# A change to a kernel

A Trainium2 kernel in raw Bass. Each change is traced through the code before it is run; then its result is given, and at the end why.

## The inputs

The reference program's inputs, by name, type and shape:

~~~text
x: float32 [64, 128, 256]
ctx_1024: float32 [64, 128, 256]
L0_xattn_W_q: float32 [256, 256]
L0_xattn_b_q: float32 [256]
L0_xattn_W_k: float32 [256, 256]
L0_xattn_b_k: float32 [256]
L0_xattn_W_v: float32 [256, 256]
L0_xattn_b_v: float32 [256]
L0_xattn_W_out: float32 [256, 256]
L0_xattn_b_out: float32 [256]
L0_ffn_W1: float32 [8, 256, 1024]
L0_ffn_b1: float32 [8, 1024]
L0_ffn_W2: float32 [8, 512, 256]
L0_ffn_b2: float32 [8, 256]
L0_ffn_Wr: float32 [256, 8]
L0_ffn_br: float32 [8]
~~~

## The kernel

This version passes the check below. Parts that the changes do not touch are left out, as marked.

~~~python
from contextlib import ExitStack
import concourse.bass as bass
from concourse import mybir
F32 = mybir.dt.float32
F32R = mybir.dt.float32r
BF16 = mybir.dt.bfloat16
I32 = mybir.dt.int32
U32 = mybir.dt.uint32
ALU = mybir.AluOpType
ACT = mybir.ActivationFunctionType
AX_X = mybir.AxisListType.X
P = 128
D = 256
KC = D // P
H = 16
DH = D // H
E = 8
TOPK = 2
F = 512
FC = F // P
EPS = 1e-5
SCALE = DH ** -0.5
GB = 4
LB = 8
HC = 4
NCH = H // HC
ROW = 272
TOK, GATE = D, D + 1
EB = 2 * P
ET = EB // P
C_ID, C_TRI, C_ONE, C_I8, C_BASE, C_THR, C_BLK, C_T8, C_P, C_PAR, C_END = 0, 128, 256, 384, 392, 400, 464, 608, 672, 673, 675
C_BQ, C_BK, C_BV, C_WR, C_ALL = 675, 677, 679, 681, 700
DT = 32
LG, RK = D, D + 32
def sizes(NB):
    T = NB * P
    REG = T + EB
    NBLK = (T * TOPK + E * (EB - 1)) // EB
    return T, REG, NBLK
def moe_layer(nc, x, ctxT, wqT, wkT, wvT, woT, bo, w1, b1, w2, b2, br, cst, out):
    NB = x.shape[0]
    T, REG, NBLK = sizes(NB)
    NI = NB // LB
    assert NB % LB == 0 and NI >= 3
    xs = nc.dram_tensor("routed_rows", (E * REG + EB, ROW), F32, kind="Internal").ap()
    outer = ExitStack()
    with outer:
        def sem(name):
            return outer.enter_context(nc.semaphore(name))
        bank = [outer.enter_context(nc.psum_tensor(f"bank{i}", [P, 512], F32)) for i in range(8)]
        consts = outer.enter_context(nc.sbuf_tensor("consts", [P, C_ALL], F32))
        cm = outer.enter_context(nc.sbuf_tensor("routed_before", [P, GB + 1, E], BF16))
        ones_bf = outer.enter_context(nc.sbuf_tensor("ones_bf", [P, P], BF16))
# ... lines 54 to 59 left out
def attention(nc, sem, bank, consts, ident, ones_bf, cm, s_const, s_carry, NB, NI, REG, xs,
              x, ctxT, wqT, wkT, wvT, woT, bo, br, cst, out):
    def real(t):
        return 0 <= t < NB
    def count(t, per=1, done=None):
        return t * per + (per if done is None else done)
    def groups(t, per=1):
        return (t // GB + 1) * per
    def pairs(t, per=1):
        return (t // 2 + 1) * per
    with ExitStack() as ctx:
        def sb(name, shape, dt):
            return ctx.enter_context(nc.sbuf_tensor(name, shape, dt))
        w_in = sb("w_in", [P, 4, KC, D], F32)
# ... lines 74 to 76 left out
        bob = sb("bo_rows", [P, D], F32)
# ... lines 78 to 87 left out
        st1 = sb("ln1_stats", [P, 2, 6], F32)
# ... lines 89 to 104 left out
        ct = sb("ctx_by_token", [P, NCH, P // DT, DT], F32)
# ... lines 106 to 136 left out
        tokf = sb("token_f", [P, LB], F32)
        s_w = sem("weights_loaded"); s_wh = sem("weights_hi"); s_wl = sem("weights_lo"); s_set = sem("setup_done"); s_bvr = sem("bv_columns"); s_wn = [sem(f"weight{n}_loaded") for n in range(4)]; s_bvo = sem("bv_projected"); s_bo = sem("bo_complete"); s_bke = sem("bk_masked")
        s_ldx = [sem(f"x_loaded{i}") for i in range(LB)]
        s_ldc = [sem(f"ctx_loaded{i}") for i in range(2)]; s_chi = sem("ctx_hi_part"); s_clo = sem("ctx_lo_part")
        s_ldr = [sem(f"xres_loaded{i}") for i in range(2)]
        s_st1 = sem("ln1_stats_done"); s_pr1 = sem("ln1_rstd_parts"); s_pr2 = sem("ln2_rstd_parts"); s_mv1 = sem("ln1_mv_done"); s_ve1 = sem("ln1_ve_done")
        s_rs1 = sem("ln1_rstd_done"); s_xn = sem("ln1_done")
        s_xT = sem("xT_done"); s_xh = sem("xT_hi_done"); s_xl = sem("xT_lo_done")
        s_qk = sem("qk_proj_done"); s_ev = sem("qk_copied")
        s_vm = sem("v_proj_done"); s_v = sem("v_done")
        s_s = sem("scores_done"); s_mx = sem("max_done"); s_nmh = sem("max_hi_done"); s_nm = sem("minus_max_done")
        s_mt = sem("max_T_done"); s_mT = sem("max_T_copied"); s_mrow = [sem(f"max_rows_loaded{i}") for i in range(2)]
# ... lines 149 to 155 left out
        s_top = sem("top_vals_done"); s_ix = sem("top_idx_done"); s_ixf = sem("top_idx_f_done"); s_oh = sem("onehot_done")
        s_mask = sem("mask_done"); s_gd = sem("gate_diff_done"); s_ge = sem("gate_exp_done")
        s_gden = sem("gate_den_done"); s_g1 = sem("gate1_done"); s_g2 = sem("gate2_done"); s_gg = sem("gates_oh_done")
        s_rk = sem("rank_done"); s_tp = sem("rank_read"); s_dsel = sem("dest_sel_done"); s_dstf = sem("dest_f_done")
        s_route = sem("routing_done"); s_zero = sem("v_zeroed"); s_zro = sem("zeros_set"); s_ones = sem("ones_set"); s_sc = sem("rows_scattered"); s_free = sem("row_buffers_free")
        block = ctx.enter_context(nc.Block())
        def run(before, slot):
            before()
            for t in range(NB + GB + 2):
                slot(t)
        @block.sync
        def _(sp):
            def load_x(t):
                if real(t - LB):
                    sp.wait_ge(s_xn, count(t - LB))
                sp.dma_start(x_in[:, t % LB, :], x[t]).then_inc(s_ldx[t % LB], 16)
            def load_c(g):
                if g >= 2:
                    sp.wait_ge(s_clo, KC * (g - 1))
                sp.dma_start(c_in[:, g % 2], ctxT[g]).then_inc(s_ldc[g % 2], 16)
            def before():
                for t in range(2):
                    load_x(t)
                sp.dma_start(consts[:], cst).then_inc(s_const, 16)
                for t in range(2, 4):
                    load_x(t)
                load_c(0)
                for t in range(4, LB):
                    load_x(t)
                load_c(1)
                for dst, b in ((bob, bo), (brb, br)):
                    sp.dma_start(dst[:], b.rearrange("(o n) -> o n", o=1).to_broadcast([P, b.shape[0]])).then_inc(s_w, 16)
                for t in range(LB, LB + 6):
                    load_x(t)
                load_c(2)
            def slot(t):
                if real(t - 3):
                    sp.wait_ge(s_x2, count(t - 3))
                    sp.dma_start(out[(t - 3) * P:(t - 2) * P, :], x2[:, (t - 3) % 2, :]).then_inc(s_x2d[(t - 3) % 2], 16)
                if real(t - 1):
                    if real(t - 3):
                        sp.wait_ge(s_xb, count(t - 3))
                    sp.dma_start(xres[:, (t - 1) % 2, :], x[t - 1]).then_inc(s_ldr[(t - 1) % 2], 16)
                if real(t + 14):
                    load_x(t + 14)
                if t % GB == 0 and real(t + 3 * GB):
                    load_c(t // GB + 3)
                if real(t):
                    sp.wait_ge(s_mT, count(t))
                    for part in range(2):
                        sp.dma_start(nmr[part:part + 97:32, t % 2, :],
                                     nmT[H * part:H * (part + 1), t % 2, :]).then_inc(s_mrow[t % 2], 16)
# ... lines 208 to 211 left out
        def _(pe):
            mm = nc.tensor.matmul
            def split3(dst, a_hi, a_lo, b_hi, b_lo):
                n = len(a_hi)
                for c in range(n):
                    mm(dst, a_hi[c], b_hi[c], start=(c == 0), stop=False)
                    mm(dst, a_hi[c], b_lo[c], start=False, stop=False)
                    last = mm(dst, a_lo[c], b_hi[c], start=False, stop=(c == n - 1))
                return last
            def to_T(t, bk):
                pe.wait_ge(s_xn, count(t))
                for c in range(KC):
                    last = nc.tensor.transpose(bk[:, c * P:(c + 1) * P], xn[:, t % LB, c * P:(c + 1) * P], ident)
                last.then_inc(s_xT, 1)
            def qk_proj(g, o, bk):
                par = g % 2
                if o == 0:
                    pe.wait_ge(s_xl, GB * (g + 1))
                if o == 2:
                    pe.wait_ge(s_clo, KC * (g + 1))
                w, c0, src = (0 if o < 2 else 1), (o % 2) * P, (0 if o < 2 else KC)
                split3(bk[:, :],
                       [w_hi[:, w, c, c0:c0 + P] for c in range(KC)], [w_lo[:, w, c, c0:c0 + P] for c in range(KC)],
                       [t_hi[:, par, src + c, :] for c in range(KC)], [t_lo[:, par, src + c, :] for c in range(KC)]
                       ).then_inc(s_qk, 1)
            def v_proj(t, bk):
                q, par = t % GB, (t // GB) % 2
                pe.wait_ge(s_clo, KC * (t // GB + 1))
                sl = slice(q * P, (q + 1) * P)
                split3(bk[:, 0:D],
                       [t_hi[:, par, KC + c, sl] for c in range(KC)], [t_lo[:, par, KC + c, sl] for c in range(KC)],
                       [w_hi[:, 2, c, :] for c in range(KC)], [w_lo[:, 2, c, :] for c in range(KC)]
                       ).then_inc(s_vm, 1)
            def scores(t):
                g, par, sl = t // GB, (t // GB) % 2, slice((t % GB) * P, (t % GB + 1) * P)
                q_T = (qT0[:, g % 3, sl], qT1[:, g % 2, sl])
                if t % GB == 0:
                    pe.wait_ge(s_ev, GB * (t // GB + 1))
                if real(t - 2):
                    pe.wait_ge(s_exp, count(t - 2, NCH))
                for c in range(KC):
                    for b in range(NCH):
                        rows = slice(32 * b, 32 * (b + 1))
                        last = mm(bank[b][:, c * 2 * P:(c + 1) * 2 * P].rearrange("p (e n) -> p e n", e=2),
                                  q_T[c][rows, :], kT[rows, par, c, :, sl], start=True, stop=True)
                        if c == KC - 1:
                            last.then_inc(s_s, 1)
            def scores_T(t):
                g, par, sl = t // GB, (t // GB) % 2, slice((t % GB) * P, (t % GB + 1) * P)
                q_T = (qT0[:, g % 3, sl], qT1[:, g % 2, sl])
                pe.wait_ge(s_mrow[t % 2], pairs(t, 32))
                if real(t + 1):
                    pe.wait_ge(s_mx, count(t + 1, NCH))
                else:
                    pe.wait_ge(s_exp, count(t - 1, NCH))
                for b in range(NCH):
                    mm(bank[b][:, :], ones_bf[32 * b:32 * b + 2, :], nmr[32 * b:32 * b + 2, t % 2, :], start=True, stop=False)
                for r in range(HC):
                    c, e = r // 2, r % 2
                    for b in range(NCH):
                        rows = slice(32 * b, 32 * (b + 1))
                        last = mm(bank[b][:, r * P:(r + 1) * P], kT[rows, par, c, e, sl], q_T[c][rows, :],
                                  start=False, stop=(r == HC - 1))
                        if r == HC - 1:
                            last.then_inc(s_st, 1)
            def pv(t, b):
                pe.wait_ge(s_exp, count(t, NCH, b + 1))
                if b == 0:
                    pe.wait_ge(s_v, count(t))
                    if real(t - 1):
                        pe.wait_ge(s_ct, count(t - 1))
                    if real(t - 3):
                        pe.wait_ge(s_lgt, count(t - 3))
                    if t % GB == 0 and real(t - 8):
                        pe.wait_ge(s_tp, groups(t - 8))
                for r in range(HC):
                    last = mm(bank[4][32 * r:32 * r + 32, b * P:(b + 1) * P], va[:, t % LB, HC * b + r, :],
                              pT[:, b, r * P:(r + 1) * P], start=True, stop=True)
                last.then_inc(s_pv, 1)
            def before():
                pe.wait_ge(s_const, 16)
                for q in range(GB):
                    to_T(q, bank[q])
                pe.wait_ge(s_wl, 2)
                for o in range(4):
                    qk_proj(0, o, bank[4 + o])
                for q in range(GB):
                    pe.wait_ge(s_xl, q + 1)
                    to_T(GB + q, bank[q])
                pe.wait_ge(s_wl, 4)
                for q in range(GB):
                    pe.wait_ge(s_ev, q + 1)
                    v_proj(q, bank[4 + q])
                pe.wait_ge(s_bvr, 1)
                pe.wait_ge(s_v, 2)
                for c in range(KC):
                    last = mm(bank[5][:, 0:D], ct[:, c].rearrange("p t m -> p (t m)"), w_in[:, 3, c, :],
                              start=(c == 0), stop=(c == KC - 1))
                last.then_inc(s_bvo, 1)
                pe.wait_ge(s_set, 1)
                pe.wait_ge(s_ones, 1)
                pe.wait_ge(s_v, GB)
                pe.wait_ge(s_xl, LB)
                to_T(LB, bank[6])
            def slot(t):
                q, g = t % GB, t // GB + 1
                if real(t):
                    scores(t)
                if real(GB * g):
                    if real(t - 1):
                        pe.wait_ge(s_mT, count(t - 1))
                    else:
                        pe.wait_ge(s_bo, 1)
                    qk_proj(g, q, bank[5])
                if real(t - 4):
                    pe.wait_ge(s_n2, count(t - 4))
                    pe.wait_ge(s_ct, min(t - 1, NB))
                    if not real(t - 2):
                        pe.wait_ge(s_lgt, count(t - 5))
                        if q == 2 and real(t - 10):
                            pe.wait_ge(s_tp, groups(t - 10))
                    for c in range(KC):
                        last = nc.tensor.transpose(bank[4][:, c * P:(c + 1) * P],
                                                   xr[:, (t - 4) % LB, c * P:(c + 1) * P], ident)
                    last.then_inc(s_t3, 1)
                if real(t - 3):
                    pe.wait_ge(s_cl, count(t - 3))
                    pe.wait_ge(s_v, min(t + 4, NB))
                    split3(bank[7][:, 0:D], [ch[:, c, :] for c in range(KC)], [cl[:, c, :] for c in range(KC)],
                           [w_hi[:, 3, c, :] for c in range(KC)], [w_lo[:, 3, c, :] for c in range(KC)]
                           ).then_inc(s_out, 1)
                if q == 1 and real(t - 9):
                    pe.wait_ge(s_carry, groups(t - 9, GB + 1))
                    pe.wait_ge(s_ct, min(t - 1, NB))
                    if real(t - 4):
                        pe.wait_ge(s_nT, count(t - 4))
                    mm(bank[4][:, RK:RK + GB * E], tri_bf[:], mask[:].rearrange("p b e -> p (b e)"), start=True, stop=False)
                    mm(bank[4][:, RK:RK + GB * E], ones_bf[:], cm[:, 0:GB, :].rearrange("p b e -> p (b e)"),
                       start=False, stop=True).then_inc(s_rk, 1)
                if real(t - 4):
                    pe.wait_ge(s_nT, count(t - 4))
                    for c in range(KC):
                        last = mm(bank[4][:, LG:LG + E], nT[:, c, :], wrs[:, c, :], start=(c == 0), stop=(c == KC - 1))
                    last.then_inc(s_lg, 1)
                if real(t - 1):
                    scores_T(t - 1)
                if real(t + 4):
                    if real(t - 3):
                        pe.wait_ge(s_x2, count(t - 3))
                    else:
                        pe.wait_ge(s_v, t + 4)
                    v_proj(t + 4, bank[7])
                if real(t):
# ... lines 365 to 371 left out
                if real(t + 9):
                    pe.wait_ge(s_xl, t + 9)
                    to_T(t + 9, bank[6])
                if real(t - 1):
# ... lines 376 to 379 left out
        def _(act):
            def xT_hi(t, bk):
                q, par = t % GB, (t // GB) % 2
                act.wait_ge(s_xT, count(t))
                if q == 0 and real(t - LB):
                    act.wait_ge(s_qk, GB * (t // GB - 1))
                nc.scalar.activation(t_hi[:, par, 0:KC, q * P:(q + 1) * P],
                                     bk[:, 0:D].rearrange("p (c n) -> p c n", c=KC), ACT.Copy).then_inc(s_xh, 1)
            def ctx_hi(g, c):
                act.wait_ge(s_ldc[g % 2], (g // 2 + 1) * 16)
                act.wait_ge(s_vm, GB * (g - 1))
                nc.scalar.activation(t_hi[:, g % 2, KC + c, :], c_in[:, g % 2, c, :], ACT.Copy).then_inc(s_chi, 1)
# ... lines 392 to 406 left out
            def v_rows(t, bk):
                act.wait_ge(s_vm, count(t))
                if real(t - LB):
                    act.wait_ge(s_pv, count(t - LB, NCH))
                nc.scalar.activation(va[:, t % LB, :, 0:DH], bk[:, 0:D].rearrange("p (h d) -> p h d", h=H),
                                     ACT.Copy).then_inc(s_v, 1)
            def ln1_norm(t):
                k, h = (t // 2) % 2, t % 2
                act.wait_ge(s_rs1, pairs(t))
                if real(t - LB):
                    act.wait_ge(s_xT, count(t - LB))
                nc.scalar.activation(xn[:, t % LB, :], x_in[:, t % LB, :], ACT.Identity,
                                     bias=nb1[:, k, h:h + 1], scale=rs1[:, k, h:h + 1]).then_inc(s_xn, 1)
            def exps(t, b):
                act.wait_ge(s_st, count(t, NCH, b + 1))
                if real(t - 1):
                    act.wait_ge(s_pv, count(t - 1, NCH, b + 1))
                nc.scalar.activation(pT[:, b, :], bank[b][:, :], ACT.Exp, scale=SCALE).then_inc(s_exp, 1)
            def w_part_hi(n):
                act.wait_ge(s_wn[n], 16)
                nc.scalar.activation(w_hi[:, n], w_in[:, n], ACT.Copy).then_inc(s_wh, 1)
            def before():
                for n, w in enumerate((wqT, wkT, wvT, woT)):
                    act.dma_start(w_in[:, n], w.rearrange("(c p) n -> p c n", p=P)).then_inc(s_wn[n], 16)
                ln1_norm(0)
                ln1_norm(1)
                w_part_hi(0)
                ln1_norm(2)
                ln1_norm(3)
                w_part_hi(1)
                for q in range(GB):
                    xT_hi(q, bank[q])
                w_part_hi(2)
                ln1_norm(4)
                ln1_norm(5)
                w_part_hi(3)
                ln1_norm(6)
                ln1_norm(7)
                act.wait_ge(s_bke, 1)
                for o in range(4):
                    qk_out(0, o, bank[4 + o])
                for q in range(GB):
                    xT_hi(GB + q, bank[q])
                act.wait_ge(s_ones, 1)
                for q in range(GB):
                    v_rows(q, bank[4 + q])
                ln1_norm(LB)
                xT_hi(LB, bank[6])
                ln1_norm(LB + 1)
                act.wait_ge(s_chi, 2 * KC)
            def slot(t):
                q, g = t % GB, t // GB + 1
                if real(t - 4):
                    act.wait_ge(s_rs2, count(t - 4))
                    if real(t - 4 - LB):
                        act.wait_ge(s_free, count(t - 4 - LB))
                    nc.scalar.activation(xr[:, (t - 4) % LB, 0:D], x2[:, t % 2, :], ACT.Identity,
                                         bias=nb2[:, t % 2:t % 2 + 1], scale=rs2[:, t % 2:t % 2 + 1]).then_inc(s_n2, 1)
                if real(t - 4):
                    act.wait_ge(s_t3, count(t - 4))
                    if real(t - 5):
                        act.wait_ge(s_lg, count(t - 5))
                    nc.scalar.activation(nT[:].rearrange("p c n -> p (c n)"), bank[4][:, 0:D], ACT.Copy).then_inc(s_nT, 1)
                if real(GB * g):
                    qk_out(g, q, bank[5])
                if q == 0 and real(t - 8):
                    act.wait_ge(s_gd, groups(t - 8))
                    nc.scalar.activation(ge[:], gd[:], ACT.Exp).then_inc(s_ge, 1)
                if real(t - 1):
                    for b in range(NCH):
                        exps(t - 1, b)
                if real(t):
                    act.wait_ge(s_mt, count(t))
                    if real(t - 2):
                        act.wait_ge(s_mrow[t % 2], pairs(t - 2, 32))
                    nc.scalar.activation(nmT[:, t % 2, :], bank[5][0:2 * H, 0:P // 2].bitcast(BF16),
                                         ACT.Copy).then_inc(s_mT, 1)
                if real(t - 2):
                    act.wait_ge(s_cT, count(t - 2))
                    if real(t - 3):
                        act.wait_ge(s_out, count(t - 3))
                    nc.scalar.activation(ch[:], cT[:], ACT.Copy).then_inc(s_ch, 1)
                if real(t + 4):
                    v_rows(t + 4, bank[7])
                if real(t + 9):
                    xT_hi(t + 9, bank[6])
                if q % 2 == 0 and real(GB * (g + 1)):
                    ctx_hi(g + 1, q // 2)
                if real(t + 10):
                    ln1_norm(t + 10)
            run(before, slot)
        @block.vector
        def _(dve):
            V = nc.vector
            def ln1_stats(t):
                n = pairs(t)
                for h in range(2):
                    dve.wait_ge(s_ldx[(t + h) % LB], (t // LB + 1) * 16)
                    V.bn_stats(st1[:, h, :], x_in[:, (t + h) % LB, :]).then_inc(s_st1, 1)
                dve.wait_ge(s_st1, 2 * n)
                if n > 1:
                    dve.wait_ge(s_rs1, n - 1)
                for h in range(2):
                    V.bn_aggr(mv1[:, h, :], st1[:, h, :]).then_inc(s_mv1, 1)
                dve.wait_ge(s_mv1, 2 * n)
                V.tensor_scalar(ve1[:], mv1[:, :, 1], EPS, None, ALU.add).then_inc(s_ve1, 1)
            def xT_lo(t, bk):
                q, par = t % GB, (t // GB) % 2
                dve.wait_ge(s_xh, count(t))
                V.tensor_tensor(t_lo[:, par, 0:KC, q * P:(q + 1) * P], bk[:, 0:D].rearrange("p (c n) -> p c n", c=KC),
                                t_hi[:, par, 0:KC, q * P:(q + 1) * P].bitcast(F32), ALU.subtract).then_inc(s_xl, 1)
            def maxima(t, b):
                dve.wait_ge(s_s, count(t, NCH, b + 1))
                V.tensor_reduce(mx[:, t % 2, HC * b:HC * (b + 1)], bank[b][:, :].rearrange("p (h k) -> p h k", h=HC),
                                AX_X, ALU.max).then_inc(s_mx, 1)
            def top2(t):
                n, b0 = groups(t), t % LB
                dve.wait_ge(s_lgt, count(t + GB - 1))
                for q in range(GB):
                    V.max(mx8[:, q, :], lg[:, b0 + q, :]).then_inc(s_top, 1)
                dve.wait_ge(s_top, n * GB)
                for q in range(GB):
                    V.max_index(ix8[:, q, :], mx8[:, q, :], lg[:, b0 + q, :]).then_inc(s_ix, 1)
                V.tensor_tensor(gd[:], mx8[:, :, 1], mx8[:, :, 0], ALU.subtract).then_inc(s_gd, 1)
            def onehots(t):
                n = groups(t)
                dve.wait_ge(s_ix, n * GB)
                V.tensor_copy(ixf[:], ix8[:, :, 0:TOPK]).then_inc(s_ixf, 1)
                dve.wait_ge(s_ixf, n)
                for k in range(TOPK):
                    last = V.tensor_tensor(oh[:, :, k, :], ixf[:, :, k:k + 1].to_broadcast([P, GB, E]),
                                           consts[:, C_I8:C_I8 + E].rearrange("p (o e) -> p o e", o=1).to_broadcast([P, GB, E]),
                                           ALU.is_equal)
                last.then_inc(s_oh, 1)
                dve.wait_ge(s_oh, n)
                V.tensor_tensor(mask[:], oh[:, :, 0, :], oh[:, :, 1, :], ALU.add).then_inc(s_mask, 1)
            def carry(t, q):
                if q == 0:
                    dve.wait_ge(s_mask, groups(t))
                    V.tensor_copy(cm[:, 0, :], cm[:, GB, :]).then_inc(s_carry, 1)
                dve.wait_ge(s_carry, groups(t, GB + 1) - (GB - q))
                V.tensor_tensor(cm[:, q + 1, :], cm[:, q, :], mask[:, q, :], ALU.add).then_inc(s_carry, 1)
            def gates(t, step):
                n = groups(t)
                if step == 0:
                    dve.wait_ge(s_ge, n)
                    V.tensor_scalar(gden[:], ge[:], 1.0, None, ALU.add).then_inc(s_gden, 1)
                if step == 1:
                    dve.wait_ge(s_gden, n)
# ... lines 556 to 564 left out
            def ranks(t):
                dve.wait_ge(s_rk, groups(t))
                V.tensor_tensor(tpos[:], bank[4][:, RK:RK + GB * E].rearrange("p (b e) -> p b e", b=GB),
                                consts[:, C_BASE:C_BASE + E].rearrange("p (o e) -> p o e", o=1).to_broadcast([P, GB, E]),
                                ALU.add).then_inc(s_tp, 1)
            def dests(t):
                n = groups(t)
                dve.wait_ge(s_tp, n)
                for k in range(TOPK):
                    V.tensor_tensor(dsel[:, :, k, :], oh[:, :, k, :], tpos[:], ALU.mult).then_inc(s_dsel, 1)
            def dest_sums(t):
                n = groups(t)
                dve.wait_ge(s_dsel, TOPK * n)
                V.tensor_reduce(dstf[:], dsel[:], AX_X, ALU.add).then_inc(s_dstf, 1)
            def row_ends(t):
                n = groups(t)
                b0, par = t % LB, (t // GB) % 2
                dve.wait_ge(s_dstf, n)
                if real(t - LB):
                    dve.wait_ge(s_free, count(t - LB + GB - 1))
                V.tensor_copy(dsti[:, par], dstf[:])
                dve.wait_ge(s_gg, TOPK * n)
                V.tensor_tensor(xr[:, b0:b0 + GB, GATE:GATE + E], gg[:, :, 0, :], gg[:, :, 1, :], ALU.add)
                V.tensor_copy(xr[:, b0:b0 + GB, TOK].bitcast(I32), tokf[:, b0:b0 + GB]).then_inc(s_route, 1)
                V.tensor_scalar(tokf[:, b0:b0 + GB], tokf[:, b0:b0 + GB], float(LB * P), None, ALU.add)
            def w_part_lo(n):
                dve.wait_ge(s_wh, n + 1)
                V.tensor_tensor(w_lo[:, n], w_in[:, n], w_hi[:, n].bitcast(F32), ALU.subtract).then_inc(s_wl, 1)
            def before():
                V.memset(mhalf[:], -0.5)
                V.memset(zero[:], 0.0).then_inc(s_zro, 1)
                V.memset(cm[:, GB, :], 0.0)
                V.memset(ones_bf[:], 1.0)
                V.memset(xr[:, :, GATE + E:ROW], 0.0)
                ln1_stats(0)
                ln1_stats(2)
                dve.wait_ge(s_const, 16)
                for c in range(KC):
                    last = V.tensor_tensor(bke[:, c, :], bkc[:, c:c + 1].to_broadcast([P, 2]),
                                           consts[:, C_PAR:C_PAR + 2], ALU.mult)
                last.then_inc(s_bke, 1)
                w_part_lo(0)
                w_part_lo(1)
                for q in range(GB):
                    xT_lo(q, bank[q])
                ln1_stats(4)
                w_part_lo(2)
                ln1_stats(6)
                w_part_lo(3)
                V.tensor_copy(tri_bf[:], consts[:, C_TRI:C_TRI + P])
                V.tensor_copy(id_bf[:], ident)
                for b in range(LB):
                    last = V.tensor_scalar(tokf[:, b:b + 1], consts[:, C_P:C_P + 1], float(P * b), None, ALU.add)
                last.then_inc(s_set, 1)
                for c in range(KC):
                    last = V.tensor_copy(ct[:, c].rearrange("p t m -> p (t m)"), bvc[:, c:c + 1].to_broadcast([P, P]))
                last.then_inc(s_bvr, 1)
                for q in range(GB):
                    xT_lo(GB + q, bank[q])
                ln1_stats(LB)
                ln1_stats(LB + 2)
                dve.wait_ge(s_w, 32)
                dve.wait_ge(s_bvo, 1)
                V.tensor_tensor(bob[:], bob[:], bank[5][:, 0:D], ALU.add).then_inc(s_bo, 1)
            def slot(t):
                q = t % GB
                if real(t - 2):
                    dve.wait_ge(s_pv, count(t - 2, NCH))
                    V.transpose(ct[:].rearrange("p b t m -> p (b t m)"), bank[4][:, :]).then_inc(s_ct, 1)
                if real(t):
                    for b in range(NCH):
                        maxima(t, b)
                    dve.wait_ge(s_mx, count(t, NCH))
                    if real(t - 1):
                        dve.wait_ge(s_mt, count(t - 1))
                    V.scalar_tensor_tensor(nm[:, 0, :], mx[:, t % 2, :], -1.0, zero[:], ALU.mult, ALU.add).then_inc(s_nmh, 1)
                if real(t - 2):
                    dve.wait_ge(s_ct, count(t - 2))
                    V.reciprocal(rs[:], ct[:, :, :, DH]).then_inc(s_rs, 1)
                if real(t):
                    dve.wait_ge(s_nmh, count(t))
                    V.scalar_tensor_tensor(nm[:, 1, :], mx[:, t % 2, :], -1.0, nm[:, 0, :], ALU.mult,
                                           ALU.subtract).then_inc(s_nm, 1)
                if real(t + 8):
                    xT_lo(t + 8, bank[6])
                u = t - 3
                if real(u):
                    dve.wait_ge(s_out, count(u))
                    dve.wait_ge(s_xb, count(u))
                    if real(u - 2):
                        dve.wait_ge(s_n2, count(u - 2))
                        dve.wait_ge(s_x2d[u % 2], pairs(u - 2, 16))
                    V.tensor_tensor(x2[:, u % 2, :], bank[7][:, 0:D], xrb[:, u % 2, :], ALU.add).then_inc(s_x2, 1)
                if real(t - 2):
                    dve.wait_ge(s_rs, count(t - 2))
                    for k in range(2):
                        last = V.tensor_tensor(cn[:, :, :, k, :].rearrange("p c t m -> p c t m"), ct[:, k:NCH:2, :, 0:DH],
                                               rs[:, k:NCH:2, :].rearrange("p c (t o) -> p c t o", o=1)
                                               .to_broadcast([P, KC, P // DT, DH]), ALU.mult)
                    last.then_inc(s_cn, 1)
                if real(u):
                    dve.wait_ge(s_x2, count(u))
                    V.bn_stats(st2[:], x2[:, u % 2, :]).then_inc(s_st2, 1)
                if real(t - 2):
                    dve.wait_ge(s_cn, count(t - 2))
# ... lines 670 to 672 left out
                if real(t - 4):
                    dve.wait_ge(s_lg, count(t - 4))
                    V.tensor_tensor(lg[:, (t - 4) % LB, :], bank[4][:, LG:LG + E], brb[:], ALU.add).then_inc(s_lgt, 1)
                if q == 1 and real(t - 9):
                    ranks(t - 9)
                if real(u):
                    dve.wait_ge(s_st2, count(u))
                    V.bn_aggr(mv2[:, u % 2, :], st2[:]).then_inc(s_mv2, 1)
                if q == 1 and real(t - 9):
                    dests(t - 9)
                    gates(t - 9, 2)
                if real(u):
                    dve.wait_ge(s_mv2, count(u))
                    if real(u - 1):
                        dve.wait_ge(s_rs2, count(u - 1))
                    V.tensor_scalar(ve2[:], mv2[:, u % 2, 1:2], EPS, None, ALU.add).then_inc(s_ve2, 1)
                if q == 1 and real(t - 9):
                    dest_sums(t - 9)
                    gates(t - 9, 3)
                    row_ends(t - 9)
                if q == 3 and real(t - 7):
                    top2(t - 7)
                if q == 0 and real(t - 8):
                    onehots(t - 8)
                    carry(t - 8, 0)
# ... lines 698 to 707 left out
        def _(pool):
            G = nc.gpsimd
            def rstd(s_ve, s_pr, s_done, n, ve, mean, half, minus, rstd, shift):
                pool.wait_ge(s_ve, n)
                G.tensor_tensor(minus, zero[:, 0:half], mean, ALU.subtract).then_inc(s_pr, 1)
                G.tensor_tensor(rstd, ve, mhalf[:, 0:half], ALU.pow).then_inc(s_pr, 1)
                pool.wait_ge(s_pr, 2 * n)
                G.tensor_tensor(shift, minus, rstd, ALU.mult).then_inc(s_done, 1)
            def rstd1(t):
                n, k = pairs(t), (t // 2) % 2
                if n > 2:
                    pool.wait_ge(s_xn, 2 * (n - 2))
                rstd(s_ve1, s_pr1, s_rs1, n, ve1[:], mv1[:, :, 0], 2, nm1[:], rs1[:, k], nb1[:, k])
            def ctx_lo(g, c):
                pool.wait_ge(s_chi, KC * g + c + 1)
                G.tensor_tensor(t_lo[:, g % 2, KC + c, :], c_in[:, g % 2, c, :], t_hi[:, g % 2, KC + c, :].bitcast(F32),
                                ALU.subtract).then_inc(s_clo, 1)
            def free_rows(t):
                pool.wait_ge(s_sc, count(t, 16 * TOPK))
                pool.sem_inc(s_free, 1)
            def scatter(t):
                for k in range(TOPK):
                    G.indirect_dma_start(out=xs[:, :],
                                         out_offset=bass.IndirectOffsetOnAxis(
                                             ap=dsti[:, (t // GB) % 2, t % GB, k:k + 1], axis=0),
                                         in_=xr[:, t % LB, :], in_offset=None).then_inc(s_sc, 16)
            def ctx_first(g):
                pool.wait_ge(s_ldc[g % 2], 16)
                for c in range(KC):
                    G.tensor_copy(t_hi[:, g, KC + c, :], c_in[:, g, c, :]).then_inc(s_chi, 1)
                for c in range(KC):
                    ctx_lo(g, c)
            def before():
                G.memset(va[:].rearrange("p b h d -> p (b h d)"), 0.0).then_inc(s_zero, 1)
                pool.wait_ge(s_zero, 1)
                G.memset(va[:, :, :, DH:DH + 1], 1.0).then_inc(s_ones, 1)
                pool.wait_ge(s_zro, 1)
                rstd1(0)
                rstd1(2)
                ctx_first(0)
                rstd1(4)
                rstd1(6)
                ctx_first(1)
                rstd1(8)
                rstd1(10)
                pool.wait_ge(s_bo, 1)
            def slot(t):
                q, g = t % GB, t // GB + 1
                if real(t - 2):
                    u = t - 2
                    pool.wait_ge(s_ldr[u % 2], pairs(u, 16))
                    if real(u - 2):
                        pool.wait_ge(s_x2, count(u - 2))
                    G.tensor_tensor(xrb[:, u % 2, :], xres[:, u % 2, :], bob[:], ALU.add).then_inc(s_xb, 1)
                if real(t - 11):
                    free_rows(t - 11)
                if real(t - 10):
                    pool.wait_ge(s_route, groups(t - 10))
                    scatter(t - 10)
                if q % 2 == 1 and real(GB * (g + 1)):
                    ctx_lo(g + 1, q // 2)
                if real(t - 3):
                    u, k = t - 3, (t - 3) % 2
                    if real(u - 2):
                        pool.wait_ge(s_n2, count(u - 2))
                    rstd(s_ve2, s_pr2, s_rs2, count(u), ve2[:], mv2[:, k, 0:1], 1, nm2[:, k:k + 1],
                         rs2[:, k:k + 1], nb2[:, k:k + 1])
                if real(t - 2):
                    pool.wait_ge(s_ch, count(t - 2))
                    if real(t - 3):
                        pool.wait_ge(s_out, count(t - 3))
                    G.tensor_tensor(cl[:], cT[:], ch[:].bitcast(F32), ALU.subtract).then_inc(s_cl, 1)
                if t % 2 == 1 and real(t + 11):
                    rstd1(t + 11)
                if t == NB + GB + 1:
                    pool.wait_ge(s_route, NB // GB)
                    for b in range(NB - GB, NB):
                        scatter(b)
            run(before, slot)
            pool.wait_ge(s_sc, 16 * TOPK * NB)
def experts(nc, sem, bank, consts, ident, ones_bf, cm, T, REG, NBLK, xs, w1, b1, w2, b2, out):
    U = 4
    NT = NBLK
    NI = -(-NT // U)
    NTH = T // EB
    HM = FC // 2
    with ExitStack() as ctx:
        def sb(name, shape, dt):
            return ctx.enter_context(nc.sbuf_tensor(name, shape, dt))
# ... lines 797 to 839 left out
        def turns(eng, first, slot, last):
            first()
            for u in range(U):
                slot(0, u)
            with eng.Fori(1, NI - 1) as i:
                for u in range(U):
                    slot(i, u)
            for u in range(NT - U * (NI - 1)):
                slot(NI - 1, u)
            last(NI - 1, NT - U * (NI - 1))
        def blk(i, u):
            return i * U + u
        def real(i, u):
            return not isinstance(i, int) or 0 <= i * U + u < NT
        def n(i, u, per=1, done=None):
            return i * (U * per) + (u * per + (per if done is None else done))
        def n2(i, u):
            return i * (U // 2 * 16) + (u // 2 + 1) * 16
        def idle_rows(eng, experts):
            for e in experts:
                r = eng.value_load(prow[0:1, e:e + 1], min_val=0, max_val=E * REG - EB)
                eng.dma_start(xs[bass.ds(r, EB), :].rearrange("(t p) c -> p t c", p=P), pad).then_inc(s_pd, 16)
        @block.sync
        def _(sp):
            def load_rows(i, u):
                r = sp.value_load(tab[0:1, 1, bass.ds(blk(i, u), 1)], min_val=0, max_val=E * REG)
                if real(i, u - 2):
                    sp.wait_ge(s_xT, n(i, u - 2))
                    sp.wait_ge(s_meta, n(i, u - 2))
                sp.dma_start(xb[:, u % 2], xs[bass.ds(r, EB), :].rearrange("(t p) c -> p t c", p=P)).then_inc(s_ld[u % 2], 16)
            def load_w1(i, u):
                e = sp.value_load(tab[0:1, 0, bass.ds(blk(i, u), 1)], min_val=0, max_val=E - 1)
                if real(i, u - 2):
                    sp.wait_ge(s_w1h, n(i, u - 2, KC))
                    sp.wait_ge(s_w1l, n(i, u - 2, KC))
                sp.dma_start(w1r[:, u % 2], w1.rearrange("e k n -> (e k) n")[bass.ds(e * D, D), :]
                             .rearrange("(c p) n -> p c n", p=P)).then_inc(s_w1[u % 2], 16)
# ... lines 877 to 890 left out
            def slot(i, u):
                if real(i, u + 2):
                    load_rows(i, u + 2)
                    load_w1(i, u + 2)
            turns(sp, first, slot, lambda i, u: None)
        @block.tensor
        def _(pe):
            mm = nc.tensor.matmul
            def first():
                mm(bank[0][:, 0:E], ones_bf[:], cm[:, GB, :], start=True, stop=True).then_inc(s_cnt, 1)
                pe.wait_ge(s_b1l, 16)
                nc.tensor.transpose(bank[5][:, 0:E * 2 * FC], b1r[:], ident[0:E * 2 * FC, 0:E * 2 * FC]).then_inc(s_b1t, 1)
                to_T(0, 0)
            def to_T(i, u):
                pe.wait_ge(s_ld[u % 2], n2(i, u))
                if real(i, u - 1):
                    pe.wait_ge(s_xl, n(i, u - 1))
                for c in range(KC):
                    for t in range(ET):
                        last = nc.tensor.transpose(bank[4][:, c * EB + t * P:c * EB + (t + 1) * P],
                                                   xb[:, u % 2, t, c * P:(c + 1) * P], ident)
                last.then_inc(s_xT, 1)
            def up(i, u, bk, half, side):
                k = u % 2
                for m in range(HM):
                    at = side * F + (HM * half + m) * P
                    dst = bk[:, m * EB:(m + 1) * EB]
                    for c in range(KC):
                        mm(dst, w1h[:, k, c, at:at + P], xh[:, k, c, :], start=(c == 0), stop=False)
                        mm(dst, w1h[:, k, c, at:at + P], xl[:, k, c, :], start=False, stop=False)
                        last = mm(dst, w1l[:, k, c, at:at + P], xh[:, k, c, :], start=False, stop=(c == KC - 1))
                return last
# ... lines 923 to 935 left out
            def expert(i, u):
                return pe.value_load(tab[0:1, 0, bass.ds(blk(i, u), 1)], min_val=0, max_val=E - 1)
            def slot(i, u):
                pe.wait_ge(s_xl, n(i, u))
                pe.wait_ge(s_w1l, n(i, u, KC))
                for half in range(2):
                    if real(i, u - 1):
                        pe.wait_ge(s_sa, n(i, u - 1, FC, HM * (half + 1)))
                    up(i, u, bank[2 * half], half, 0).then_inc(s_a, 1)
                    if real(i, u - 1):
                        pe.wait_ge(s_ac, n(i, u - 1, FC, HM * (half + 1)))
                    up(i, u, bank[2 * half + 1], half, 1).then_inc(s_g, 1)
                    if half == 0 and real(i, u + 1):
                        to_T(i, u + 1)
                if real(i, u - 1):
                    if isinstance(i, int) and blk(i, u) == 1:
                        pe.wait_ge(s_w2l, E)
                    down(i, u - 1, expert(i, u - 1))
            def last(i, u):
                down(i, u - 1, expert(i, u - 1))
# ... lines 956 to 958 left out
            def first():
                for e in range(E):
                    act.wait_ge(s_w2[e], 16)
                    nc.scalar.activation(w2h[:, e * FC * D:(e + 1) * FC * D], w2r[:, e, :], ACT.Copy).then_inc(s_w2h, 1)
                act.wait_ge(s_pad, 1)
                idle_rows(act, range(E // 2))
                act.dma_start(xs[E * REG:E * REG + EB, :].rearrange("(t p) c -> p t c", p=P), pad).then_inc(s_pd, 16)
                w1_hi(0, 0)
                x_hi(0, 0)
            def w1_hi(i, u):
                act.wait_ge(s_w1[u % 2], n2(i, u))
                if real(i, u - 2):
                    act.wait_ge(s_g, n(i, u - 2, 2))
                for c in range(KC):
                    nc.scalar.activation(w1h[:, u % 2, c, :], w1r[:, u % 2, c, :], ACT.Copy).then_inc(s_w1h, 1)
            def x_hi(i, u):
                act.wait_ge(s_xT, n(i, u))
                if real(i, u - 2):
                    act.wait_ge(s_g, n(i, u - 2, 2))
                nc.scalar.activation(xh[:, u % 2].rearrange("p c n -> p (c n)"), bank[4][:, :], ACT.Copy).then_inc(s_xh, 1)
            def silu(i, u, half):
                act.wait_ge(s_a, n(i, u, 2, half + 1))
                act.wait_ge(s_meta, n(i, u))
                for m in range(HM):
                    c = HM * half + m
                    if real(i, u - 1):
                        act.wait_ge(s_ac, n(i, u - 1, FC, c + 1))
                    nc.scalar.activation(sa[:, c, :], bank[2 * half][:, m * EB:(m + 1) * EB], ACT.Silu,
                                         bias=b1c[:, u % 2, c:c + 1]).then_inc(s_sa, 1)
            def gated_bias(i, u):
                if isinstance(i, int) and blk(i, u) == 0:
                    act.wait_ge(s_b2, 16)
                act.wait_ge(s_meta, n(i, u))
                e = act.value_load(tab[0:1, 0, bass.ds(blk(i, u), 1)], min_val=0, max_val=E - 1)
                if real(i, u - 2):
                    act.wait_ge(s_yg, n(i, u - 2, ET))
                for t in range(ET):
                    nc.scalar.activation(b2g[:, u % 2, t, :], b2r[:, bass.ds(e * D, D)], ACT.Copy,
                                         scale=gt[:, u % U, t:t + 1]).then_inc(s_bg, 1)
            def act_hi(i, u, half):
                act.wait_ge(s_ac, n(i, u, FC, HM * (half + 1)))
                if real(i, u - 2):
                    act.wait_ge(s_y, n(i, u - 2, ET))
                sl = slice(HM * half, HM * (half + 1))
                nc.scalar.activation(ah[:, u % 2, sl, :], ac[:, sl, :], ACT.Copy).then_inc(s_ah, 1)
            def slot(i, u):
                if real(i, u + 1):
                    w1_hi(i, u + 1)
                silu(i, u, 0)
                act_hi(i, u, 0)
                gated_bias(i, u)
                silu(i, u, 1)
                if real(i, u + 1):
                    x_hi(i, u + 1)
                act_hi(i, u, 1)
            turns(act, first, slot, lambda i, u: None)
        @block.vector
        def _(dve):
            V = nc.vector
# ... lines 1018 to 1020 left out
            def step(ins):
                steps[0] += 1
                ins.then_inc(s_t, 1)
                dve.wait_ge(s_t, steps[0])
# ... lines 1025 to 1054 left out
            def first():
                for e in range(E):
                    dve.wait_ge(s_w2h, e + 1)
                    sl = slice(e * FC * D, (e + 1) * FC * D)
                    V.tensor_tensor(w2l[:, sl], w2r[:, e, :], w2h[:, sl].bitcast(F32), ALU.subtract).then_inc(s_w2l, 1)
                w1_lo(0, 0)
                dve.wait_ge(s_b1, 1)
                meta(0, 0)
                x_lo(0, 0)
            def w1_lo(i, u):
                for c in range(KC):
                    dve.wait_ge(s_w1h, n(i, u, KC, c + 1))
                    V.tensor_tensor(w1l[:, u % 2, c, :], w1r[:, u % 2, c, :], w1h[:, u % 2, c, :].bitcast(F32),
                                    ALU.subtract).then_inc(s_w1l, 1)
            def meta(i, u):
                dve.wait_ge(s_ld[u % 2], n2(i, u))
                if real(i, u - U):
                    dve.wait_ge(s_add, n(i, u - U, 16 * ET))
                V.tensor_copy(tk[:, u % U, :], xb[:, u % 2, :, TOK].bitcast(I32))
                e = dve.value_load(tab[0:1, 0, bass.ds(blk(i, u), 1)], min_val=0, max_val=E - 1)
                for t in range(ET):
                    V.tensor_copy(gt[:, u % U, t:t + 1], xb[:, u % 2, t, bass.ds(e + GATE, 1)])
                V.tensor_copy(b1c[:, u % 2, :], b1T[:, bass.ds(e * (2 * FC), 2 * FC)]).then_inc(s_meta, 1)
            def x_lo(i, u):
                dve.wait_ge(s_xh, n(i, u))
                V.tensor_tensor(xl[:, u % 2].rearrange("p c n -> p (c n)"), bank[4][:, :],
                                xh[:, u % 2].rearrange("p c n -> p (c n)").bitcast(F32), ALU.subtract).then_inc(s_xl, 1)
            def mult(i, u, half):
                dve.wait_ge(s_g, n(i, u, 2, half + 1))
                if real(i, u - 1):
                    dve.wait_ge(s_ah, n(i, u - 1, 2, half + 1))
                for m in range(HM):
                    c = HM * half + m
                    dve.wait_ge(s_sa, n(i, u, FC, c + 1))
                    V.scalar_tensor_tensor(ac[:, c, :], bank[2 * half + 1][:, m * EB:(m + 1) * EB],
                                           b1c[:, u % 2, FC + c:FC + c + 1], sa[:, c, :], ALU.add, ALU.mult).then_inc(s_ac, 1)
            def act_lo(i, u, half):
                dve.wait_ge(s_ah, n(i, u, 2, half + 1))
                sl = slice(HM * half, HM * (half + 1))
                V.tensor_tensor(al[:, u % 2, sl, :], ac[:, sl, :], ah[:, u % 2, sl, :].bitcast(F32),
                                ALU.subtract).then_inc(s_al, 1)
            def gate(i, u):
                dve.wait_ge(s_meta, n(i, u))
                dve.wait_ge(s_bg, n(i, u, ET))
                if real(i, u - 2):
                    dve.wait_ge(s_add, n(i, u - 2, 16 * ET))
                for t in range(ET):
                    dve.wait_ge(s_y, n(i, u, ET, t + 1))
                    V.scalar_tensor_tensor(yg[:, u % 2, t, :], bank[6 + t][:, 0:D], gt[:, u % U, t:t + 1],
                                           b2g[:, u % 2, t, :], ALU.mult, ALU.add).then_inc(s_yg, 1)
            def slot(i, u):
                if real(i, u + 1):
                    w1_lo(i, u + 1)
                mult(i, u, 0)
                if real(i, u + 1):
                    meta(i, u + 1)
                act_lo(i, u, 0)
                mult(i, u, 1)
                if real(i, u + 1):
                    x_lo(i, u + 1)
                act_lo(i, u, 1)
                if real(i, u - 1):
                    gate(i, u - 1)
            turns(dve, first, slot, lambda i, u: gate(i, u - 1))
        @block.gpsimd
        def _(pool):
            def slot(i, u):
                for t in range(ET):
                    pool.wait_ge(s_yg, n(i, u, ET, t + 1))
                    if t == 0 and real(i, u - 1):
                        pool.wait_ge(s_add, n(i, u - 1, 16 * ET))
                    pool.sem_inc(s_turn, 1)
                    nc.gpsimd.indirect_dma_start(out=out[:, :],
                                                 out_offset=bass.IndirectOffsetOnAxis(ap=tk[:, u % U, t:t + 1], axis=0),
                                                 in_=yg[:, u % 2, t, :], in_offset=None, compute_op=ALU.add).then_inc(s_add, 16)
            turns(pool, lambda: None, slot, lambda i, u: None)
            pool.wait_ge(s_add, 16 * ET * NT)
_INS = ["x", "ctx_1024", "L0_xattn_W_q", "L0_xattn_W_k", "L0_xattn_W_v", "L0_xattn_W_out", "L0_xattn_b_out",
        "L0_ffn_W1", "L0_ffn_b1", "L0_ffn_W2", "L0_ffn_b2", "L0_ffn_br"]
_TRANSPOSED = ("L0_xattn_W_q", "L0_xattn_W_k", "L0_xattn_W_v", "L0_xattn_W_out")
def shape_constants(NB):
    import numpy as np
    T, REG, NBLK = sizes(NB)
# ... lines 1138 to 1152 left out
def kernel(**inputs):
# ... lines 1154 to 1158 left out
    NB = inputs["x"].shape[0]
# ... lines 1160 to 1171 left out
    for name, a in laid.items():
        arrays[f"in_{name}"] = a
        args.append(nc.dram_tensor(f"in_{name}", a.shape, mybir.dt.from_np(a.dtype), kind="ExternalInput").ap())
    args.append(nc.dram_tensor("out_rows", (NB * P + EB, D), F32, kind="ExternalOutput").ap())
# ... lines 1176 to 1179 left out
~~~

## The check

Each version is built for the chip and then run in the instruction-level simulator with its race detector on. The run must end, and the outputs must be finite and agree with the reference within bounds. A version can fail by a data race, a semaphore race, a deadlock, NaN or inf, wrong values, a read of memory that it has not written, or a refusal by the build. The simulator fills memory that was never written with NaN and refuses most reads of bytes that still belong to an earlier tile.

## Change 1, to the kernel above

~~~diff
--- before.py
+++ after.py
@@ -174,11 +174,9 @@
                     sp.wait_ge(s_clo, KC * (g - 1))
                 sp.dma_start(c_in[:, g % 2], ctxT[g]).then_inc(s_ldc[g % 2], 16)
             def before():
-                for t in range(2):
+                for t in range(4):
                     load_x(t)
                 sp.dma_start(consts[:], cst).then_inc(s_const, 16)
-                for t in range(2, 4):
-                    load_x(t)
                 load_c(0)
                 for t in range(4, LB):
                     load_x(t)
@@ -278,6 +276,8 @@
                 pe.wait_ge(s_exp, count(t, NCH, b + 1))
                 if b == 0:
                     pe.wait_ge(s_v, count(t))
+                    if t == 0:
+                        pe.wait_ge(s_bo, 1)
                     if real(t - 1):
                         pe.wait_ge(s_ct, count(t - 1))
                     if real(t - 3):
@@ -302,26 +302,24 @@
                 for q in range(GB):
                     pe.wait_ge(s_ev, q + 1)
                     v_proj(q, bank[4 + q])
-                pe.wait_ge(s_bvr, 1)
-                pe.wait_ge(s_v, 2)
-                for c in range(KC):
-                    last = mm(bank[5][:, 0:D], ct[:, c].rearrange("p t m -> p (t m)"), w_in[:, 3, c, :],
-                              start=(c == 0), stop=(c == KC - 1))
-                last.then_inc(s_bvo, 1)
-                pe.wait_ge(s_set, 1)
-                pe.wait_ge(s_ones, 1)
-                pe.wait_ge(s_v, GB)
-                pe.wait_ge(s_xl, LB)
-                to_T(LB, bank[6])
             def slot(t):
                 q, g = t % GB, t // GB + 1
                 if real(t):
                     scores(t)
+                if t == 0:
+                    pe.wait_ge(s_v, GB)
+                    pe.wait_ge(s_xl, LB)
+                    to_T(LB, bank[6])
+                    pe.wait_ge(s_bvr, 1)
+                    for c in range(KC):
+                        last = mm(bank[4][:, 0:D], ct[:, c].rearrange("p t m -> p (t m)"), w_in[:, 3, c, :],
+                                  start=(c == 0), stop=(c == KC - 1))
+                    last.then_inc(s_bvo, 1)
+                    pe.wait_ge(s_set, 1)
+                    pe.wait_ge(s_ones, 1)
                 if real(GB * g):
                     if real(t - 1):
                         pe.wait_ge(s_mT, count(t - 1))
-                    else:
-                        pe.wait_ge(s_bo, 1)
                     qk_proj(g, q, bank[5])
                 if real(t - 4):
                     pe.wait_ge(s_n2, count(t - 4))
@@ -611,6 +609,7 @@
                 w_part_lo(2)
                 ln1_stats(6)
                 w_part_lo(3)
+                ln1_stats(LB)
                 V.tensor_copy(tri_bf[:], consts[:, C_TRI:C_TRI + P])
                 V.tensor_copy(id_bf[:], ident)
                 for b in range(LB):
@@ -621,11 +620,7 @@
                 last.then_inc(s_bvr, 1)
                 for q in range(GB):
                     xT_lo(GB + q, bank[q])
-                ln1_stats(LB)
                 ln1_stats(LB + 2)
-                dve.wait_ge(s_w, 32)
-                dve.wait_ge(s_bvo, 1)
-                V.tensor_tensor(bob[:], bob[:], bank[5][:, 0:D], ALU.add).then_inc(s_bo, 1)
             def slot(t):
                 q = t % GB
                 if real(t - 2):
@@ -645,6 +640,10 @@
                     dve.wait_ge(s_nmh, count(t))
                     V.scalar_tensor_tensor(nm[:, 1, :], mx[:, t % 2, :], -1.0, nm[:, 0, :], ALU.mult,
                                            ALU.subtract).then_inc(s_nm, 1)
+                if t == 0:
+                    dve.wait_ge(s_w, 32)
+                    dve.wait_ge(s_bvo, 1)
+                    V.tensor_tensor(bob[:], bob[:], bank[4][:, 0:D], ALU.add).then_inc(s_bo, 1)
                 if real(t + 8):
                     xT_lo(t + 8, bank[6])
                 u = t - 3
@@ -759,13 +758,13 @@
                     if real(u - 2):
                         pool.wait_ge(s_x2, count(u - 2))
                     G.tensor_tensor(xrb[:, u % 2, :], xres[:, u % 2, :], bob[:], ALU.add).then_inc(s_xb, 1)
+                if q % 2 == 1 and real(GB * (g + 1)):
+                    ctx_lo(g + 1, q // 2)
                 if real(t - 11):
                     free_rows(t - 11)
                 if real(t - 10):
                     pool.wait_ge(s_route, groups(t - 10))
                     scatter(t - 10)
-                if q % 2 == 1 and real(GB * (g + 1)):
-                    ctx_lo(g + 1, q // 2)
                 if real(t - 3):
                     u, k = t - 3, (t - 3) % 2
                     if real(u - 2):
~~~

### Trace

1. The hunks in order.
 - SP `before`: `load_x(0..3)` now precede the `consts` load (`s_ldx[0..3]`, `s_const`).
 - PE `pv`: at t = 0, b = 0 it gains a wait on `s_bo` (bank 4).
 - PE `before`: loses the bias product on bank 5, `to_T(LB, bank[6])`, and the waits on `s_bvr`, `s_v` 2, `s_set`, `s_ones`, `s_v` GB and `s_xl` LB.
 - PE `slot`: at t = 0, after `scores(0)`, these return, with the product in bank 4. The `s_bo` wait before `qk_proj` goes.
 - DVE `before`: `ln1_stats(LB)` moves ahead of the `tri_bf` copy (`st1`, `mv1`, `ve1`), and the `bob` addition goes.
 - DVE `slot`: at t = 0 the `bob` addition follows the second `nm` write and reads bank 4.
 - Pool `slot`: `ctx_lo` moves ahead of `free_rows` and `scatter`.

2. SP loads. Each x slot has its own semaphore, and `consts` keeps `s_const` with its waits of 16. `load_x(2)` and `load_x(3)` have `real(t - LB)` false, so they wait for nothing. No count changes; this closes.

3. `ln1_stats(8)` earlier: can it stall? n = pairs(8) = 5. It waits for `s_ldx[0]` and `s_ldx[1]` at 32, for `s_st1` at 10 and for `s_rs1` at 4.
 - The loads of tiles 8 and 9 need `s_xn` at 9 - 8 = 1 and then 2, which come from `ln1_norm(0)` and `ln1_norm(1)`, early on ACT.
 - `s_rs1` = 4 is `rstd1(6)`, which waits for `s_xn` at 4 and for `ve1` of `ln1_stats(6)`, already issued.
 - Pool reaches `rstd1(6)` after `ctx_first(0)`, which needs only its load.
 None of these needs a later DVE instruction. `mv1` is protected by `dve.wait_ge(s_rs1, n - 1)`. This closes.

4. The bias product in bank 4. Bank 4 last held `v_proj(0, bank[4])`, read by `v_rows(0, bank[4])`. PE now runs `pe.wait_ge(s_v, GB)` before the product, so that read is complete.
 - Operand `ct` is written by the copies that end in `s_bvr`, and `pe.wait_ge(s_bvr, 1)` is kept.
 - `w_in[:, 3]` is in place, because `s_wl` = 4 follows its load and split.
 - DVE reads bank 4 after `s_bvo`, then raises `s_bo`.
 - The next printed writer of bank 4 is `pv(0, 0)`, which waits for `s_bo` 1. Other printed users of bank 4 on PE begin at slot 4.
 - The next DVE write to `ct` is the slot 2 transpose, behind `s_pv` 4.
 Bank 4 is ordered.

5. Bank 5 without the `s_bo` wait. `qk_proj(1, 0, bank[5])` in slot 0 follows `s_v` = 4 on the PE queue, so `v_rows(1)` has read bank 5. Bank 6 is covered likewise: `to_T(8, bank[6])` follows the same wait, which covers `v_rows(2)`. Both close.

6. Banks 0 to 3 at `scores(0)`. The removed block held `pe.wait_ge(s_xl, LB)`, and the new code places it after `scores(t)`. Who used banks 0 to 3 last?
 - PE `before` ran `to_T(GB + q, bank[q])` for q = 0..3, so tiles 4..7 sit transposed in columns 0:256 of banks 0..3.
 - ACT reads them in `xT_hi(GB + q, bank[q])`, and DVE reads them in `xT_lo(GB + q, bank[q])`, which raises `s_xl` to 5..8.
 - `scores(0)` writes `bank[b][:, c * 2 * P:(c + 1) * 2 * P]` for b = 0..3 and c = 0, 1: columns 0:256, then 256:512, on all 128 partitions. The c = 0 part covers exactly the bytes being read.
 In the old order `s_xl` >= 8 was waited for before slot 0, and each `xT_lo` follows its `xT_hi` through `s_xh`. So both readers were done.

7. Does another wait before `scores(0)` cover these readers? The PE waits after `to_T(7, bank[3])`, one at a time:
 - `s_wl` 4: raised by `w_part_lo(3)`, which DVE issues before the `xT_lo(GB + q)` loop. It says nothing about them.
 - `s_ev` 1..4 in the `v_proj` loop and `s_ev` 4 in `scores(0)`. The body of `qk_out` is left out, but its four calls stand on ACT before the `xT_hi(GB + q)` loop, and group 0 is counted as `GB`. No printed line ties it to tiles 4..7.
 - `s_clo` KC = 2 in `v_proj`: Pool's `ctx_lo(0, 0..1)`, from `ctx_first(0)`, independent of the x transposes.
 - In `scores(0)`, `real(t - 2)` is false, so `s_exp` is not waited for.
 - Inside the transposes, `pe.wait_ge(s_xl, q + 1)` reaches only 4, which frees banks 0..3 from tiles 0..3.
 The highest `s_xl` known to PE before `scores(0)` is 4. Nothing orders the reads of tiles 4..7 against the score writes.

8. Could queue timing save it? After the fourth `s_ev`, PE has only `v_proj(3)` (six matmuls of 256 columns) before `scores(0)`. ACT starts `xT_hi(4..7)` only after that same fourth `qk_out`, and DVE follows each of them. The intervals can plausibly overlap. The Trainium skill (PSUM page) says that a PE write and a VectorE or ScalarE access to one bank and quadrant at once raise a collision instead of being arbitrated. Even without an overlap in time, no semaphore orders the pair. If the scores land first, `t_hi` and `t_lo` for tiles 4..7 hold scores.

9. Deadlock in the new slot 0? `scores(0)` needs `s_ev` 4. `to_T(8)` needs `s_xn` 9, through `rstd1(8)`, which Pool issues before its `s_bo` wait. ACT's `xT_hi(8, bank[6])` then gets `s_xT` 9. DVE reaches the `bob` addition after `maxima(0)`, fed by `scores(0)`, and `s_bvo` is raised by PE without `s_bo`. `xT_lo(8)` follows. No cycle appears in the printed lines.

10. Pool `ctx_lo` earlier. At slot 1 it needs `s_chi` 5, from ACT's `ctx_hi(2, 0)` at the end of slot 0. That ACT work waits for no later scatter: `s_free` is first needed by ACT at slot 12 and concerns tile 0, freed by Pool in slot 11. This closes.

11. Ranking: the bank 4 move, the bias order and the Pool move hold. The write of banks 0..3 by `scores(0)` without `s_xl` = 8 is missing its order on every schedule, and it comes at the first slot. The race detector should report it before any output is compared. Wrong values could follow from the same fault but come later. Forecast: a data race on PSUM banks 0 to 3.

Verdict before the run: it fails with a data race (chance of passing: 4 in 100).

### Result

The version failed with a data race.

~~~text
PsumBankConflict: PSUM bank conflict (core 0): PE WRITE(bank0) and the earlier Activation READ(bank0) both use PSUM bank 0, partitions 0-31, and nothing orders them: the earlier instruction is Activation instruction #27 and engine PE is only synchronized with Activation instructions through #26.
Prior Instruction I-6668 : ACT Activation wait:S[xT_done]>=5 out=[dt.float32r@t_hi_set+2048:[[4096, 128], [512, 2], [1, 128]]] in=[dt.float32@bank0_set:[[512, 128], [1, 256]], 0, 1, 0] func=ActivationFunctionType.Copy  update:S[xT_hi_done]++1
Current Instruction I-745 :  PE Matmult wait:S[qk_copied]>=4 out=[dt.float32@bank0_set:[[512, 128], [1, 256]]] in=[dt.float32@k_T_by_parity_set:[[4096, 32], [512, 2], [1, 128]], dt.float32@q_T0_set:[[1536, 32], [1, 128]]] start_tensor_calc=True stop_tensor_calc=True tile_size=(32, 128) tile_position=(0, 0) 
~~~

## Trying a fix

Steps 6 and 7 found this fault. The message's Activation read, waiting for `xT_done` >= 5, is `xT_hi(4, bank[0])`; the PE write, waiting for `qk_copied` >= 4, is `scores(0)` with c = 0. PE must know `s_xl` = 8 before that first matmul.

~~~diff
--- before.py
+++ after.py
@@ -305,9 +305,10 @@
             def slot(t):
                 q, g = t % GB, t // GB + 1
+                if t == 0:
+                    pe.wait_ge(s_xl, LB)
                 if real(t):
                     scores(t)
                 if t == 0:
                     pe.wait_ge(s_v, GB)
-                    pe.wait_ge(s_xl, LB)
                     to_T(LB, bank[6])
                     pe.wait_ge(s_bvr, 1)
~~~

Each `xT_lo` follows its `xT_hi` through `s_xh`, so `s_xl` = 8 puts both readers of banks 0 to 3 before `scores(0)`. DVE raises it in `before`, where nothing needs a slot 0 score or the bias product, so no cycle appears. The bias product stays in bank 4 behind `s_v` = 4, and `pv(0, 0)` waits for `s_bo`. The remaining risk is a user of bank 4 or 5 in the left-out lines. Chance of passing: 91 in 100.

The patched version passed the check.

The run confirms in the simulator that the message is gone and no other fault follows; the version was not run on a chip. The patch cures the fault. "before that first matmul" asks too much: `scores(0)` needs `s_xl` = 5 for bank 0 and 8 only for bank 3. The one wait gives up overlap of the first banks' scores with reads of later tiles. The end of PE `before` would also serve.

## Why change 1 failed

A PE write to a PSUM bank needs a semaphore order after earlier ACT and DVE reads of the same bank and quadrant; the rule comes from the PSUM page of the Trainium skill, since the chip does not arbitrate them. Before the change, the `s_xl` wait for `LB` at the end of PE `before` supplied that order. Should the accesses coincide, the chip flags a collision and the reads may be wrong. Not run on a chip.

The trace in hindsight. The trace's forecast was right. Steps 6 and 7 decided it and hold.

Step 1 is inexact in one detail: the wait for `s_v` 2 does not return, and `pe.wait_ge(s_v, GB)` covers it.

Step 7 rested partly on `qk_out`, whose body is left out; the message, which shows the ACT read outside what PE was synchronized with, settles that doubt. Step 8's overlap in time was not tested on a chip. The patched version still moves `ln1_stats(LB)`, the product to bank 4, the `bob` addition and the Pool `ctx_lo`, and it passed, so the simulator found no fault in what steps 3, 4, 9 and 10 judged; no run tested those moves one by one.

To carry over. When a wait is moved past a call on the same engine, check which earlier accesses by other engines to the PSUM banks that the call writes no remaining wait covers, and recount the semaphore value still known without it.
